# A change to a kernel

A Trainium2 kernel in raw Bass. Each change is traced through the code before it is run; then its result is given, and at the end why.

## The kernel

This version passes the check below. Parts that the changes do not touch are left out, as marked.

~~~python
from contextlib import ExitStack
import concourse.bass as bass
from concourse import mybir
F32 = mybir.dt.float32
BF16 = mybir.dt.bfloat16
I32 = mybir.dt.int32
U32 = mybir.dt.uint32
ALU = mybir.AluOpType
ACT = mybir.ActivationFunctionType
AX = mybir.AxisListType.X
P = 128
EPS = 1e-5
EPS_DEN = 1e-6
RSQRT_MAGIC = float(0x5F3759DF)
def live(index, count):
    return not isinstance(index, int) or 0 <= index < count
def at_least(eng, sem, count):
    if not isinstance(count, int) or count > 0:
        eng.wait_ge(sem, count)
def run_steps(eng, body, first, lo, hi, last, unroll, ring):
    assert (hi - lo) % unroll == 0 and unroll % ring == 0
    for s in range(first, lo):
        body(s, s % ring)
    with eng.Fori(0, (hi - lo) // unroll) as i:
        for s in range(lo, lo + unroll):
            body(i * unroll + s, s % ring)
    for s in range(hi, last):
        body(s, s % ring)
def run_quads(eng, body, first, lo, hi, last):
    assert (hi - lo) % 2 == 0
    for q in range(first, lo):
        for k in range(4):
            body(q, k, q % 2)
    with eng.Fori(0, (hi - lo) // 2) as i:
        for q in range(lo, lo + 2):
            for k in range(4):
                body(i * 2 + q, k, q % 2)
    for q in range(hi, last):
        for k in range(4):
            body(q, k, q % 2)
def tiles(first, count=1):
    return bass.ds(first, count) if not isinstance(first, int) else slice(first, first + count)
def flat(ap):
    return ap.rearrange("p a b -> p (a b)")
class Series:
    def __init__(self, eng, sem, base):
        self.eng, self.sem, self.count = eng, sem, base
    def done(self, ins):
        ins.then_inc(self.sem, 1)
        self.count = self.count + 1
    def wait(self):
        at_least(self.eng, self.sem, self.count)
def rstd_steps(nc, series, st, width, scratch, rs, nm):
    mean_even, sq_even, mean_odd, sq_odd = st[1], st[2], st[4], st[5]
    ve, y, t, mean2 = scratch
    tensor, scalar, fused = nc.vector.tensor_tensor, nc.vector.tensor_scalar, nc.vector.scalar_tensor_tensor
    series.wait()
    yield series.done(tensor(t, mean_even, mean_odd, ALU.subtract))
    yield series.done(tensor(ve, sq_even, sq_odd, ALU.add))
    yield series.done(tensor(mean2, mean_even, mean_odd, ALU.add))
    series.wait()
    yield series.done(scalar(ve, ve, 1.0 / width, EPS, ALU.mult, ALU.add))
    yield series.done(fused(out=t, in0=t, scalar=0.25, in1=t, op0=ALU.mult, op1=ALU.mult))
    series.wait()
    yield series.done(tensor(ve, ve, t, ALU.add))
    series.wait()
    yield series.done(scalar(t.bitcast(I32), ve.bitcast(I32), 1, None, ALU.logical_shift_right))
    series.wait()
    yield series.done(scalar(y.bitcast(I32), t.bitcast(I32), -1.0, RSQRT_MAGIC, ALU.mult, ALU.add))
    for k in range(3):
        series.wait()
        yield series.done(tensor(t, y, y, ALU.mult))
        series.wait()
        yield series.done(fused(out=t, in0=t, scalar=-0.5, in1=ve, op0=ALU.mult, op1=ALU.mult))
        series.wait()
        yield series.done(fused(out=rs if k == 2 else y, in0=t, scalar=1.5, in1=y, op0=ALU.add, op1=ALU.mult))
    series.wait()
    yield fused(out=nm, in0=mean2, scalar=-0.5, in1=rs, op0=ALU.mult, op1=ALU.mult)
RSTD_STEPS = 17
BIAS_AT = 14
NORMS_IN_STEP = (6, 6, 6)
ALLOC_STEPS = 17
def finish(steps):
    for ins in steps:
        pass
    return ins
def build(nc, x, wq, wk, wv, wo, bq, bk, bv, bo, w_router_t, gate_up, down, w_gate_t, w_up_t, w_down_t, out):
    B, S, D = x.shape
    NH = 16
    HD = D // NH
    E = w_router_t.shape[1]
    F = w_gate_t.shape[1]
    FC = F // P
    NTOK = B * S
    NT = NTOK // P
    TPB = S // P
    ST = (NTOK + E * (P - 1)) // P
    GT = 4
    NG = NT // GT
    QUADS = -(-ST // 4)
    GD = GT * D
    KVW = NH * HD * HD
    CW = D + NH
    assert D == P and TPB == 2 and NT % GT == 0
    RW = 2 * D + 4
    SCALE, SHIFT, TOKEN = 2 * D, 2 * D + 1, 2 * D + 2
    x_dram = x.rearrange("b s d -> (b s) d").rearrange("(t p) d -> p t d", p=P)
    out_rows = out.rearrange("b s d -> (b s) d")
    sorted_rows = nc.dram_tensor("sorted_rows", (ST * P, RW), F32, kind="Internal").ap()
    sorted_tiles = sorted_rows.rearrange("(j p) d -> p j d", p=P)
    cleared_rows = sorted_rows.rearrange("(p j) d -> p j d", p=P)
    with ExitStack() as ctx:
        def sb(name, shape, dt=F32):
            return ctx.enter_context(nc.sbuf_tensor(name, shape, dt))
        def sem(name):
            return ctx.enter_context(nc.semaphore(name))
        col_index = sb("col_index", [P, P])
        row_index = sb("row_index", [P, 1])
        row_start = sb("row_start", [P, 1])
        ident = sb("ident", [P, P])
        upto = sb("upto", [P, P])
        ones = sb("ones", [P, E])
        before_bf = sb("before_bf", [P, P], BF16)
        ones_bf = sb("ones_bf", [P, P], BF16)
        from_last = sb("from_last", [P, E])
        row_index_less = sb("row_index_less", [P, 1])
        head_start = sb("head_start", [P, CW])
        in_head = sb("in_head", [P, CW])
        head_mask = sb("head_mask", [P, CW])
        wait_taker = sb("wait_taker", [P, 1])
        w_qkv = sb("w_qkv", [P, 3 * D])
        w_o = sb("w_o", [P, D])
        w_r = sb("w_r", [P, E])
        w_g = sb("w_g", [P, F])
        w_u = sb("w_u", [P, F])
        w_d = sb("w_d", [P, FC, D])
        w_exp = sb("w_exp", [P, E, 2 * F])
        w_exp_down = sb("w_exp_down", [P, E, FC, D])
        bias = sb("bias", [P, 4 * D])
        bias_left = sb("bias_left", [P, 4 * D])
        bias_part = sb("bias_part", [P, 3, 4 * D], BF16)
        bias_rows = sb("bias_rows", [P, 4 * D], BF16)
        rows = sb("rows", [P, ST, RW])
        stats = sb("stats", [P, NT, 6])
        rs1 = sb("rs1", [P, NT])
        nm1 = sb("nm1", [P, NT])
        scratch1 = sb("scratch1", [P, 4, NT])
        xn = sb("xn", [P, 2, D])
        xnT = sb("xnT", [P, 2, D])
        neg = sb("neg", [P, 2, 2 * D])
        ex = sb("ex", [P, 2, 2 * D])
        rl = sb("rl", [P, 2, 2 * D])
        qk = sb("qk", [P, 4, 2 * D])
        vv = sb("vv", [P, 2, CW])
        qT = sb("qT", [P, D])
        carry = sb("carry", [P, CW])
        carried = sb("carried", [P, CW])
        kv = sb("kv", [P, 4, KVW])
        zq = sb("zq", [P, D])
        den = sb("den", [P, NH])
        rden = sb("rden", [P, NH])
        prod = sb("prod", [P, KVW])
        num = sb("num", [P, D])
        att = sb("att", [P, 2, D])
        attT = sb("attT", [P, D])
        rstd2 = sb("rstd2", [P, 2, GT * (NG + 1)])
        nmean2 = sb("nmean2", [P, 2, GT * (NG + 1)])
        stats2 = sb("stats2", [P, 2, GT, 6])
        scratch2 = sb("scratch2", [P, 4, 2, GT])
        ya = sb("ya", [P, 2, GD])
        xm = sb("xm", [P, 2, GD])
        xmT = sb("xmT", [P, 2, GD])
        silu_g = sb("silu_g", [P, FC, GD])
        hT = sb("hT", [P, FC, GD])
        top = sb("top", [P, 2, GT])
        first_top = sb("first_top", [P, GT])
        is_top = sb("is_top", [P, GT, E])
        chosen = sb("chosen", [P, 2, GT, E], BF16)
        half_tanh = sb("half_tanh", [P, GT])
        score = sb("score", [P, 2, GT])
        taken = sb("taken", [P, 2, E])
        room = sb("room", [P, 2, E])
        shift = sb("shift", [P, 2, E])
        need = sb("need", [P, E], I32)
        given = sb("given", [P, E])
        shift_new = sb("shift_new", [P, E])
        shift_gain = sb("shift_gain", [P, E])
        room_left = sb("room_left", [P, E])
        shift_taken = sb("shift_taken", [P, E])
        moved = sb("moved", [P, E])
        in_new = sb("in_new", [P, GT, E])
        slot_of = sb("slot_of", [P, GT, E])
        slot = sb("slot", [P, GT])
        slot_i = sb("slot_i", [P, NT], I32)
        all_ends = sb("all_ends", [P, NG + 1, E])
        passed = sb("passed", [P, NG, E])
        tile_rank = sb("tile_rank", [P, 1])
        tile_expert = sb("tile_expert", [1, P], I32)
        xs = sb("xs", [P, 2, D])
        xsT = sb("xsT", [P, 2, D])
        w_now = sb("w_now", [P, 2, 2 * F])
        silu_e = sb("silu_e", [P, 2, F])
        hT_e = sb("hT_e", [P, 2, F])
        stats3 = sb("stats3", [P, 4, 6])
        scratch3 = sb("scratch3", [P, 4, 4])
        rstd3 = sb("rstd3", [P, 2, 4])
        nmean3 = sb("nmean3", [P, 2, 4])
        yn = sb("yn", [P, 4, D])
        token_i = sb("token_i", [P, ST], I32)
        pair = [ctx.enter_context(nc.psum_tensor(f"banks{2 * i}", [P, 1024], F32)) for i in range(4)]
        bank = [pair[i // 2][:, 512 * (i % 2):512 * (i % 2 + 1)] for i in range(8)]
        CHUNKS = [(0, 4), (4, 12), (12, NT)]
        s_x = [sem(f"x_loaded{i}") for i in range(len(CHUNKS))]
        s_w = sem("attention_weights_loaded")
        s_bias = sem("bias_loaded")
        s_w2 = sem("ffn_weights_loaded")
        s_wexp = sem("expert_weights_loaded")
        s_iota = sem("indices_written")
        s_const = sem("constants_written")
        s_zero = sem("zeros_written")
        s_cleared = sem("sorted_rows_cleared")
        s_setup = sem("setup_steps")
        s_bias_clear = sem("bias_rows_cleared")
        s_bias_part = sem("bias_parts_made")
        s_bias_left = sem("bias_left_made")
        s_mask_series = sem("mask_steps")
        s_bias_rows = sem("bias_rows_written")
        s_norm1 = sem("norm1_ready")
        s_xn = sem("xn_ready")
        s_xn_t = sem("xn_transposed")
        s_xnT = sem("xnT_ready")
        s_qkv = sem("qkv_projected")
        s_neg = sem("negative_parts_ready")
        s_elu = sem("elu_halves_ready")
        s_v = sem("v_ready")
        s_qk = sem("qk_ready")
        s_kv = sem("kv_ready")
        s_z = sem("z_summed")
        s_q_t = sem("q_transposed")
        s_qT = sem("qT_ready")
        s_carried = sem("carry_multiplied")
        s_c_out = sem("carried_stored")
        s_s = sem("state_summed")
        s_chain = sem("attention_steps")
        s_recip = sem("denominator_inverted")
        s_att = sem("att_ready")
        s_att_t = sem("att_transposed")
        s_attT = sem("attT_ready")
        s_y = sem("y_projected")
        s_y_out = sem("y_stored")
        s_series2 = sem("norm_steps2")
        s_norm2 = sem("norms2_ready")
        s_x1 = sem("residual_added")
        s_ya = sem("attention_normed")
        s_xm = sem("xm_ready")
        s_xm_t = sem("xm_transposed")
        s_xmT = sem("xmT_ready")
        s_gu = sem("shared_gate_up")
        s_silu = sem("shared_silu")
        s_h = sem("shared_h")
        s_sh = sem("shared_down")
        s_sh_out = sem("shared_stored")
        s_logit = sem("logits_ready")
        s_top = sem("top_found")
        s_route = sem("routing_steps")
        s_chosen = sem("expert_chosen")
        s_rank = sem("ranks_counted")
        s_alloc = sem("allocation_steps")
        s_slot = sem("slots_ready")
        s_tanh = sem("half_tanh_ready")
        s_score = sem("score_ready")
        s_scale = sem("scales_ready")
        s_scattered = sem("rows_scattered")
        s_tile_rank = sem("tile_ranks_ready")
        s_tile_row = sem("tile_ranks_turned")
        s_experts = sem("tile_experts_ready")
        s_quad = [sem(f"quad_loaded{i}") for i in range(4)]
        s_loaded = sem("slot_quads_loaded")
        s_xs = sem("xs_ready")
        s_xs_t = sem("xs_transposed")
        s_xsT = sem("xsT_ready")
        s_wn = sem("expert_weights_copied")
        s_gue = sem("expert_gate_up")
        s_silue = sem("expert_silu")
        s_he = sem("expert_h_ready")
        s_de = sem("expert_down")
        s_sum = sem("ffn_summed")
        s_stats3 = sem("ffn_stats_ready")
        s_series3 = sem("norm_steps3")
        s_yn = sem("ffn_normed")
        s_fin = sem("output_ready")
        s_fin_last = sem("last_outputs_ready")
        s_out = sem("output_stored")
        CH = 6
        Z_READ, S_READ = [2, 1], [3, 2]
        SN = RSTD_STEPS + 1
        EXTRA, MAINS_FROM = 2, 12
        SQ = RSTD_STEPS + 1
        NORM_STEPS = [4, 3, 2, 1]
        ADDED_BY_POOL = 4 * (QUADS - 2)
        ps_qkv = [bank[0], bank[1]]
        ps_s = [pair[1], pair[2]]
        ps_xT, ps_o = bank[6], bank[7]
        ps_t2, ps_r, ps_y2, ps_rank = bank[6], bank[0], bank[1], bank[7]
        ps_g, ps_u = [bank[2], bank[3]], [bank[4], bank[5]]
        ps_gue, ps_ye, ps_xs = [bank[2], bank[3]], [bank[0], bank[1]], bank[6]
        ps_turn = bank[5]
        block = ctx.enter_context(nc.Block())
        @block.sync
        def _(sp):
            for c, (t0, t1) in enumerate(CHUNKS):
                sp.dma_start(rows[:, t0:t1, 0:D], x_dram[:, t0:t1, :]).then_inc(s_x[c], 16)
                if c == 0:
                    for n, w in enumerate((wq, wk, wv)):
                        sp.dma_start(w_qkv[:, n * D:(n + 1) * D], w).then_inc(s_w, 16)
                    sp.dma_start(w_o[:], wo).then_inc(s_w, 16)
            sp.dma_start(w_r[:], w_router_t).then_inc(s_w2, 16)
            sp.dma_start(w_g[:], w_gate_t).then_inc(s_w2, 16)
            sp.dma_start(w_u[:], w_up_t).then_inc(s_w2, 16)
            sp.dma_start(w_d[:], w_down_t.rearrange("(c f) h -> f c h", f=P)).then_inc(s_w2, 16)
            sp.wait_ge(s_zero, 1)
            for j in range(0, ST, ST - NT):
                n = min(ST - NT, ST - j)
                sp.dma_start(cleared_rows[:, j:j + n, :], rows[:, NT:NT + n, :]).then_inc(s_cleared, 16)
            for e in range(0, E, 4):
                sp.dma_start(w_exp[:, e:e + 4, :],
                             gate_up[e:e + 4].rearrange("e h f -> h e f")).then_inc(s_wexp, 16)
                for c in range(FC):
                    sp.dma_start(w_exp_down[:, e:e + 4, c, :],
                                 down[e:e + 4, c * P:(c + 1) * P].rearrange("e f h -> f e h")).then_inc(s_wexp, 16)
            sp.wait_ge(s_scattered, 16 * NT)
            quads = [(q, min(q + 4, ST)) for q in range(0, ST, 4)]
            for n, (j0, j1) in enumerate(quads):
                if n >= 4:
                    sp.wait_ge(s_quad[n % 4], 16 * (n // 4))
                    sp.sem_inc(s_loaded, 1)
                sp.dma_start(rows[:, j0:j1, :], sorted_tiles[:, j0:j1, :]).then_inc(s_quad[n % 4], 16)
            for n in range(len(quads), len(quads) + 4):
                sp.wait_ge(s_quad[n % 4], 16 * (n // 4))
                sp.sem_inc(s_loaded, 1)
        @block.gpsimd
        def _(pool):
            whole = dict(allow_small_or_imprecise_dtypes=True)
            nc.gpsimd.iota(col_index[:], [[1, P]], 0, 0, **whole).then_inc(s_iota, 1)
            nc.gpsimd.iota(row_index[:], [[0, 1]], 0, 1, **whole).then_inc(s_iota, 1)
            nc.gpsimd.iota(row_index_less[:], [[0, 1]], 1 - HD, 1, **whole)
            nc.gpsimd.iota(head_start[:, 0:D].rearrange("p (h d) -> p h d", h=NH), [[HD, NH], [0, HD]], 0, 0, **whole)
            nc.gpsimd.iota(head_start[:, D:CW], [[HD, NH]], 0, 0, **whole).then_inc(s_iota, 1)
            nc.gpsimd.iota(row_start[:], [[0, 1]], 0, P, **whole).then_inc(s_iota, 1)
            nc.gpsimd.memset(rows[:, NT:ST, :], 0.0).then_inc(s_zero, 1)
            nc.gpsimd.iota(rows[:, 0:NT, TOKEN], [[-P, NT]], NTOK, -1, **whole)
            nc.gpsimd.memset(rows[:, 0:NT, TOKEN + 1], 0.0)
            nc.gpsimd.memset(bias_rows[:], 0.0).then_inc(s_bias_clear, 1)
            def step1(t, u):
                pool.wait_ge(s_elu, 2 * (t + 1))
                at_least(pool, s_att, t - 3)
                nc.gpsimd.tensor_tensor(qk[:, u, :], ex[:, u % 2, :], rl[:, u % 2, :], ALU.add).then_inc(s_qk, 1)
                pool.wait_ge(s_qk, t + 1)
                pool.wait_ge(s_v, t + 1)
                at_least(pool, s_s, t - 2)
                k = qk[:, u, D:2 * D].rearrange("p (h o d) -> p h o d", h=NH, o=1).to_broadcast([P, NH, HD, HD])
                v = vv[:, u % 2, 0:D].rearrange("p (h m o) -> p h m o", h=NH, o=1).to_broadcast([P, NH, HD, HD])
                nc.gpsimd.tensor_tensor(kv[:, u, :].rearrange("p (h m d) -> p h m d", h=NH, m=HD),
                                        k, v, ALU.mult).then_inc(s_kv, 1)
            run_steps(pool, step1, 0, 4, 28, NT, 8, 4)
            for g in range(NG):
                u = g % 2
                own = slice(GT * g, GT * (g + 1))
                pool.wait_ge(s_tanh, g + 1)
                nc.gpsimd.tensor_scalar(score[:, u, :], half_tanh[:], 0.5, 0.5,
                                        ALU.mult, ALU.add).then_inc(s_score, 1)
                pool.wait_ge(s_score, g + 1)
                pos = slice(GT * (g + 1), GT * (g + 2))
                nc.gpsimd.tensor_tensor(rows[:, own, SCALE], rstd2[:, 0, pos], score[:, u, :],
                                        ALU.mult).then_inc(s_scale, 1)
                nc.gpsimd.tensor_tensor(rows[:, own, SHIFT], nmean2[:, 0, pos], score[:, u, :],
                                        ALU.mult).then_inc(s_scale, 1)
                pool.wait_ge(s_scale, 2 * g + 2)
                pool.wait_ge(s_sh_out, g + 1)
                pool.wait_ge(s_slot, g + 1)
                if g == 0:
                    pool.wait_ge(s_cleared, 16 * len(range(0, ST, ST - NT)))
                for t in range(GT * g, GT * (g + 1)):
                    nc.gpsimd.indirect_dma_start(
                        out=sorted_rows, out_offset=bass.IndirectOffsetOnAxis(ap=slot_i[:, t:t + 1], axis=0),
                        in_=rows[:, t, :], in_offset=None).then_inc(s_scattered, 16)
            for j in range(ST + 1):
                if j < ADDED_BY_POOL:
                    r = flat(rows[:, j:j + 1, 0:D])
                    pool.wait_ge(s_yn, j + 1)
                    nc.gpsimd.tensor_tensor(r, r, yn[:, j % 4, :], ALU.add).then_inc(s_fin, 1)
                if j > 0:
                    if j <= ADDED_BY_POOL:
                        pool.wait_ge(s_fin, j)
                    else:
                        pool.wait_ge(s_fin_last, j - ADDED_BY_POOL)
                    nc.gpsimd.indirect_dma_start(
                        out=out_rows, out_offset=bass.IndirectOffsetOnAxis(ap=token_i[:, j - 1:j], axis=0),
                        in_=rows[:, j - 1, 0:D], in_offset=None,
                        bounds_check=NTOK - 1, oob_is_err=False).then_inc(s_out, 16)
            pool.wait_ge(s_out, 16 * ST)
        @block.scalar
        def _(act):
            for n, b in enumerate((bq, bk, bv, bo)):
                act.dma_start(bias[:, n * D:(n + 1) * D],
                               b.rearrange("(o d) -> o d", o=1).to_broadcast([P, D])).then_inc(s_bias, 16)
            def bias_row(n):
                if n:
                    act.wait_ge(s_bias_left, n)
                nc.scalar.copy(bias_part[:, n, :], (bias_left if n else bias)[:]).then_inc(s_bias_part, 1)
                act.wait_ge(s_bias_part, n + 1)
                row = slice(32 * n, 32 * n + 1)
                nc.scalar.copy(bias_rows[row, :], bias_part[row, n, :]).then_inc(s_bias_rows, 1)
            act.wait_ge(s_bias, 64)
            act.wait_ge(s_bias_clear, 1)
            bias_row(0)
            bias_row(1)
            def step1(t, u):
                if live(t + 4, NT):
                    at = t + 4
                    act.wait_ge(s_norm1, len(CHUNKS) if not isinstance(t, int) else
                                1 + max(c for c, (t0, _) in enumerate(CHUNKS) if t0 <= at))
                    at_least(act, s_xn_t, t + 3)
                    nc.scalar.activation(xn[:, u % 2, :], flat(rows[:, tiles(at), 0:D]), ACT.Identity,
                                         bias=nm1[:, tiles(at)], scale=rs1[:, tiles(at)]).then_inc(s_xn, 1)
                if live(t + 3, NT):
                    act.wait_ge(s_xn_t, t + 4)
                    at_least(act, s_qkv, t + 2)
                    if u % 2 and live(t, NT):
                        act.wait_ge(s_q_t, t + 1)
                    nc.scalar.copy(xnT[:, (u + 3) % 2, :], ps_xT[:, 0:D]).then_inc(s_xnT, 1)
                if isinstance(t, int) and t == -3:
                    bias_row(2)
                if u % 2 and live(t, NT):
                    act.wait_ge(s_q_t, t + 1)
                    at_least(act, s_carried, t - 1)
                    nc.scalar.copy(qT[:], ps_xT[:, D:2 * D]).then_inc(s_qT, 2)
                if live(t - 2, NT):
                    act.wait_ge(s_att_t, t - 1)
                    at_least(act, s_y, t - 2)
                    nc.scalar.copy(attT[:], ps_o[:, 0:D]).then_inc(s_attT, 1)
                if live(t + 2, NT):
                    act.wait_ge(s_qkv, t + 3)
                    at_least(act, s_qk, t + 1)
                    nc.scalar.activation(neg[:, u % 2, :], ps_qkv[u % 2][:, 0:2 * D], ACT.Relu, scale=-1.0).then_inc(s_neg, 1)
                    nc.scalar.activation(rl[:, u % 2, :], ps_qkv[u % 2][:, 0:2 * D], ACT.Relu).then_inc(s_elu, 1)
                    act.wait_ge(s_neg, t + 3)
                    nc.scalar.activation(ex[:, u % 2, :], neg[:, u % 2, :], ACT.Exp, scale=-1.0).then_inc(s_elu, 1)
                    at_least(act, s_kv, t + 1)
                    nc.scalar.copy(vv[:, u % 2, 0:D], ps_qkv[u % 2][:, 2 * D:3 * D]).then_inc(s_v, 1)
                if live(t - 2, NT):
                    act.wait_ge(s_y, t - 1)
                    nc.scalar.copy(flat(rows[:, tiles(t - 2), D:2 * D]), ps_o[:, D:2 * D]).then_inc(s_y_out, 1)
                if u % 2 and live(t, NT):
                    act.wait_ge(s_carried, t + 1)
                    at_least(act, s_att, t - 1)
                    nc.scalar.copy(carried[:], ps_xT[:, 2 * D:2 * D + CW]).then_inc(s_c_out, 2)
            def step2(s, u):
                if live(s, NG):
                    for f in range(FC):
                        act.wait_ge(s_gu, 2 * s + 1 + f)
                        at_least(act, s_h, 2 * s - 1 + f)
                        nc.scalar.activation(silu_g[:, f, :], ps_g[f][:], ACT.Silu).then_inc(s_silu, 1)
                if live(s + 1, NG):
                    act.wait_ge(s_xm_t, s + 2)
                    at_least(act, s_logit, s)
                    nc.scalar.copy(xmT[:, (u + 1) % 2, :], ps_t2[:]).then_inc(s_xmT, 1)
                if live(s + 3, NG):
                    act.wait_ge(s_norm2, s + 4)
                    for k in range(GT):
                        c = tiles(GT * (s + 3) + k)
                        ins = nc.scalar.activation(
                            ya[:, (u + 1) % 2, k * D:(k + 1) * D], flat(rows[:, c, D:2 * D]),
                            ACT.Identity, bias=nmean2[:, 1, c], scale=rstd2[:, 1, c])
                        if k % 2:
                            ins.then_inc(s_ya, 1)
                if live(s + 2, NG):
                    act.wait_ge(s_norm2, s + 4)
                    at_least(act, s_xm_t, s + 1)
                    for k in range(GT):
                        c = tiles(GT * (s + 3) + k)
                        ins = nc.scalar.activation(
                            xm[:, u % 2, k * D:(k + 1) * D], flat(rows[:, tiles(GT * (s + 2) + k), 0:D]),
                            ACT.Identity, bias=nmean2[:, 0, c], scale=rstd2[:, 0, c])
                    ins.then_inc(s_xm, 1)
                if live(s, NG):
                    act.wait_ge(s_top, s + 1)
                    at_least(act, s_score, s)
                    nc.scalar.activation(half_tanh[:], top[:, u, :], ACT.Tanh, scale=0.5).then_inc(s_tanh, 1)
                    act.wait_ge(s_sh, s + 1)
                    nc.scalar.copy(rows[:, tiles(GT * s, GT), D:2 * D],
                                   ps_y2[:].rearrange("p (t d) -> p t d", d=D)).then_inc(s_sh_out, 1)
            run_steps(act, step1, -4, 4, 28, NT - 2, 8, 4)
            step2(-3, 1)
            step1(NT - 2, 2)
            step1(NT - 1, 3)
            step2(-2, 0)
            step1(NT, 0)
            step1(NT + 1, 1)
            run_steps(act, step2, -1, 1, 5, NG, 2, 2)
# ... lines 501 to 525 left out
        def _(dve):
# ... lines 527 to 529 left out
            def stats_of(t0, t1):
                for t in range(t0, t1):
                    yield nc.vector.bn_stats(stats[:, t, :], rows[:, t, 0:D])
            def norm_chunk(c, series):
                r = slice(*CHUNKS[c])
                return rstd_steps(nc, series, [stats[:, r, n] for n in range(6)], D,
                                  [scratch1[:, n, r] for n in range(4)], rs1[:, r], nm1[:, r])
# ... lines 537 to 557 left out
            def left_of_bias(n):
                dve.wait_ge(s_bias_part, n + 1)
                if n:
                    dve.wait_ge(s_bias_left, n)
                nc.vector.tensor_tensor(bias_left[:], (bias_left if n else bias)[:], bias_part[:, n, :],
                                        ALU.subtract).then_inc(s_bias_left, 1)
# ... lines 564 to 581 left out
            def first_step1(t, u):
                if isinstance(t, int) and t <= 2:
                    step1(t, u, norms_of_last_chunk(t), 1)
                else:
                    step1(t, u)
            def norms_of_last_chunk(t):
                for n in range(NORMS_IN_STEP[t]):
                    ins = next(last_norms)
                    if t == 2 and n == NORMS_IN_STEP[t] - 1:
                        ins.then_inc(s_norm1, 1)
                    yield ins
            def step1(t, u, others=iter(()), between=3):
                def other(count=between):
                    for _ in range(count):
                        next(others, None)
# ... lines 597 to 654 left out
                def wide(ap):
                    return ap.rearrange("p (o e) -> p o e", o=1).to_broadcast([P, GT, E])
# ... lines 657 to 693 left out
                def h(f):
                    dve.wait_ge(s_silu, 2 * s + 1 + f)
                    at_least(dve, s_sh, s)
                    return nc.vector.tensor_tensor(hT[:, f, :], silu_g[:, f, :], ps_u[f][:], ALU.mult).then_inc(s_h, 1)
# ... lines 698 to 722 left out
            def prepare_steps(s, u):
# ... lines 724 to 745 left out
                if kinds.start < kinds.stop:
# ... lines 747 to 752 left out
                    for n, ins in enumerate(steps):
                        if n == RSTD_STEPS:
                            ins.then_inc(s_norm2, 1)
                        yield ins
            def step2(s, u):
                slots = slot_steps(s - 1, 1 - u) if live(s - 1, NG) else iter(())
                mains = h_and_choice_steps(s, u) if live(s, NG) else iter(())
                for n, ins in enumerate(prepare_steps(s, u)):
                    for _ in range(EXTRA if n == GT - 1 else 1):
                        next(slots, None)
                    if n >= MAINS_FROM and (n - MAINS_FROM) % 2 == 0:
                        next(mains, None)
                for ins in slots:
                    pass
                for ins in mains:
                    pass
# ... lines 769 to 785 left out
            def step3(q, u, parity):
                j = 4 * q + u
                def norm_step(count=1):
                    for _ in range(count):
                        next(norms3["steps"], None)
                if u == 0 and live(q - 1, QUADS):
                    n = min(4, ST - 4 * (q - 1)) if isinstance(q, int) else 4
                    norm = Series(dve, s_series3, SQ * (q - 1))
# ... lines 794 to 797 left out
                if live(j - 8, ST):
# ... lines 799 to 801 left out
                    if live(j - 12, ST):
                        dve.wait_ge(s_fin, min(j - 11, ADDED_BY_POOL) if isinstance(j, int) else j - 11)
                    nc.vector.tensor_scalar(yn[:, u, :], flat(rows[:, i, D:2 * D]), rstd3[:, parity, u:u + 1],
                                            nmean3[:, parity, u:u + 1], ALU.mult, ALU.add).then_inc(s_yn, 1)
# ... lines 806 to 818 left out
                norm_step()
                if live(j - 8, ST) and isinstance(j, int) and j - 8 >= ADDED_BY_POOL:
                    dve.wait_ge(s_yn, j - 7)
                    nc.vector.tensor_tensor(flat(rows[:, i, 0:D]), flat(rows[:, i, 0:D]), yn[:, u, :],
# ... lines 823 to 830 left out
            def norm_quad(q, n, norm, parity):
                dve.wait_ge(s_stats3, min(4 * q, ST) if isinstance(q, int) else 4 * q)
                for ins in rstd_steps(nc, norm, [stats3[:, 0:n, k] for k in range(6)], D,
                                      [scratch3[:, k, 0:n] for k in range(4)], rstd3[:, parity, 0:n],
                                      nmean3[:, parity, 0:n]):
                    last = ins
                    yield ins
                norm.done(last)
                c = tiles(4 * (q - 1), n)
                yield nc.vector.tensor_scalar(token_i[:, c], rows[:, c, TOKEN], -1.0, float(NTOK),
                                              ALU.mult, ALU.add)
            run_quads(dve, step3, -1, 3, 11, QUADS + 2)
        @block.tensor
        def _(pe):
# ... lines 845 to 899 left out
                def gate_up_of(f):
                    if live(s, NG):
                        at_least(pe, s_h, 2 * s - 1 + f)
                        nc.tensor.matmul(ps_g[f][:], w_g[:, f * P:(f + 1) * P], xmT[:, u % 2, :],
                                         start=True, stop=True)
                        nc.tensor.matmul(ps_u[f][:], w_u[:, f * P:(f + 1) * P], xmT[:, u % 2, :],
                                         start=True, stop=True).then_inc(s_gu, 1)
# ... lines 907 to 923 left out
                def rank():
                    n = GT * E
                    pick = chosen[:, u, :, :].rearrange("p k e -> p (k e)")
                    pe.wait_ge(s_chosen, s + 1)
                    nc.tensor.matmul(ps_rank[:, 0:n], before_bf[:], pick, start=True, stop=False)
                    for k in range(1, GT):
                        nc.tensor.matmul(ps_rank[:, k * E:n], ones_bf[:], pick[:, 0:n - k * E],
                                         start=False, stop=k == GT - 1)
                    for k in range(GT):
                        ins = nc.tensor.matmul(ps_rank[:, n:n + E], ones_bf[:], pick[:, k * E:(k + 1) * E],
                                               start=k == 0, stop=k == GT - 1)
                    ins.then_inc(s_rank, 1)
# ... lines 936 to 983 left out
            pe.wait_ge(s_wexp, 16 * (E // 4) * (1 + FC))
            run_quads(pe, step3, -1, 1, 9, QUADS)
_INS = ["x", "wq", "wk", "wv", "wo", "bq", "bk", "bv", "bo", "w_router_t", "gate_up", "down",
        "w_gate_t", "w_up_t", "w_down_t"]
def kernel(**inputs):
# ... lines 989 to 1002 left out
    for name in _INS:
        a = np.ascontiguousarray(laid[name])
        arrays[f"in_{name}"] = a
        args.append(nc.dram_tensor(f"in_{name}", a.shape, mybir.dt.from_np(a.dtype), kind="ExternalInput").ap())
    out = nc.dram_tensor("out_0", laid["x"].shape, F32, kind="ExternalOutput").ap()
# ... lines 1008 to 1011 left out
~~~

## The check

Each version is built for the chip and then run in the instruction-level simulator with its race detector on. The run must end, and the outputs must be finite and agree with the reference within bounds. A version can fail by a data race, a semaphore race, a deadlock, NaN or inf, wrong values, a read of memory that it has not written, or a refusal by the build. The simulator fills memory that was never written with NaN and refuses most reads of bytes that still belong to an earlier tile.

## Change 1, to the kernel above

~~~diff
--- before.py
+++ after.py
@@ -297,7 +297,7 @@
         EXTRA, MAINS_FROM = 2, 12
         SQ = RSTD_STEPS + 1
         NORM_STEPS = [4, 3, 2, 1]
-        ADDED_BY_POOL = 4 * (QUADS - 2)
+        ADDED_BY_POOL = 4 * (QUADS - 4)
         ps_qkv = [bank[0], bank[1]]
         ps_s = [pair[1], pair[2]]
         ps_xT, ps_o = bank[6], bank[7]
~~~

### Trace

1. One hunk. `ADDED_BY_POOL = 4 * (QUADS - 2)` becomes `4 * (QUADS - 4)`. It moves the split of the final residual add between the Pool loop and DVE `step3`, and so touches `rows[:, j, 0:D]`, the four slots of `yn`, and the counts of `s_fin`, `s_fin_last`, `s_yn` and `s_out`. No shape, bank or allocation changes.

2. Sizes. `run_steps(pool, step1, 0, 4, 28, NT, 8, 4)` and `run_steps(act, step2, -1, 1, 5, NG, 2, 2)` fit NT = 32, NG = 8, NTOK = 4096. E is not printed; it comes from the shape of `w_router_t`, and the expert loads step by 4. E = 16 gives ST = (4096 + 2032) // 128 = 47 and QUADS = 12. E = 8 gives ST = 39, QUADS = 10.

3. Checking E against the DVE loop `run_quads(dve, step3, -1, 3, 11, QUADS + 2)`: q = 3..10 run in `Fori` with a symbolic q, the rest with Python integers. The DVE add requires `isinstance(j, int) and j - 8 >= ADDED_BY_POOL`, so its first row must fall at q = 11 or later. In the passing code that row is 4·(QUADS − 2), reached at j = 4·QUADS, so q = QUADS. QUADS = 10 would put it inside the symbolic loop and E = 8 is excluded. With E = 16 it is q = 12, outside. At q = 11, j = 47 is not below ST = 47, which also fits the loop stopping at 11. E = 16 is therefore taken; the old constant is 40 and the new one 32.

4. Pool's share. `if j < ADDED_BY_POOL` now adds rows 0..31, each waiting `s_yn >= j + 1` and incrementing `s_fin`. First trip: row 0, `s_fin` becomes 1. Middle: row 20 makes it 21. Last: row 31 makes it 32.

5. DVE's share. Should DVE now add rows 32..46? Row 32 belongs to j = 40, q = 10, u = 0. That q is inside `Fori`: the body receives `i * 2 + q`, which is not an int, so the condition is false when the loop is traced. Rows 32, 33, 34 and 35 (j = 40..43) are all at q = 10, and none is added. At q = 11, j = 44..47 are ints, and j − 8 = 36..39 pass the test. q = 12 adds 40..43 and q = 13 adds 44..46. DVE performs 4 + 4 + 3 = 11 adds, while Pool skipped 15 rows.

6. Can DVE itself block? Its reuse wait is `dve.wait_ge(s_fin, ... else j - 11)`. In the loop the largest is j = 43, value 32, and `s_fin` ends at 32. At q = 11 the int branch gives `min(33, 32)` = 32. All are met. Slots of `yn` for rows 32..35 have no reader left, so rewriting them for 36..39 overtakes no read; later slots are read and rewritten by DVE, as the old tail did for its rows.

7. Pool's waits after row 31. At j = 33, `elif`-side `pool.wait_ge(s_fin_last, j - ADDED_BY_POOL)` asks for 1. At j = 43 it asks for 11, at j = 44 for 12, at j = 47 for 15. The line that increments `s_fin_last` follows the printed DVE add and lies in the omitted lines; with the printed Pool wait counting from 1 per row, it is one increment per DVE add. Eleven adds give 11. The wait for 12 at j = 44 can never be met.

8. Before that point: j = 33 stores row 32 once the add of row 36 has arrived, so rows 32..35 would be stored without their FFN term. These are finite wrong values, but the comparison needs the run to end. The stores come after a later DVE add; the printed adds write rows 36 upward, and no printed write conflicts with those four reads. `s_fin_last` keeps a single producer on an in-order queue, so no semaphore race follows.

9. The end: Pool stops at j = 44, rows 43..46 are not stored, `pool.wait_ge(s_out, 16 * ST)` is not reached, and DVE has nothing left that could increment `s_fin_last`. Omitted parts of `step3` are not needed for the count beyond one increment per add.

10. Weighing: the hang follows on every schedule if QUADS = 12; the wrong rows are masked by it. Only QUADS of 13 or more would keep the first DVE row out of the loop. The forecast is a run that never ends, with Pool waiting on `s_fin_last`.

Verdict before the run: it deadlocks (chance of passing: 4 in 100).

### Result

The version deadlocked.

~~~text
DeadlockException: Deadlock detected!
simulate(): machine quiescent with 5 timeline(s) still parked — deadlock:
  The program has branches, so an instruction said to be still to come may never run.
  Core 0: PL is stuck at I-682 (RegisterMove, just before kernel.py:397): last_outputs_ready (Sem184) is 11 and must be >= 12. Everything found on this core that adds to it has run; DVE I-4761 (TensorTensor, kernel.py:822) is the last in program order.
  Core 0: PE is stuck at I-6292 (EventSemaphore, just after kernel.py:979): barrier_Pool_Activation_PE_DVE_SP_release (Sem97) is 0 and must be >= 1. PL I-6299 (EventSemaphore) would add 4, but comes 11 instructions after I-682, where PL is stuck.
  Core 0: DVE is stuck at I-6294 (EventSemaphore, just after kernel.py:822): barrier_Pool_Activation_PE_DVE_SP_release (Sem97) is 0 and must be >= 1. PL I-6299 (EventSemaphore) would add 4, but comes 11 instructions after I-682, where PL is stuck.
  Core 0: SP is stuck at I-6296 (EventSemaphore): barrier_Pool_Activation_PE_DVE_SP_release (Sem97) is 0 and must be >= 1. PL I-6299 (EventSemaphore) would add 4, but comes 11 instructions after I-682, where PL is stuck.
  Core 0: ACT is stuck at I-6290 (EventSemaphore, just after kernel.py:521): barrier_Pool_Activation_PE_DVE_SP_release (Sem97) is 0 and must be >= 1. PL I-6299 (EventSemaphore) would add 4, but comes 11 instructions after I-682, where PL is stuck.
~~~

## Trying a fix

Steps 5 and 7 already found this fault: `last_outputs_ready` at 11, needed at 12 by PL, is `s_fin_last` lacking the adds of rows 32..35. Ending the DVE loop at q = 9 makes q = 10 a Python integer and restores them.

~~~diff
--- before.py
+++ after.py
@@ -840,5 +840,5 @@
                 yield nc.vector.tensor_scalar(token_i[:, c], rows[:, c, TOKEN], -1.0, float(NTOK),
                                               ALU.mult, ALU.add)
-            run_quads(dve, step3, -1, 3, 11, QUADS + 2)
+            run_quads(dve, step3, -1, 3, 9, QUADS + 2)
         @block.tensor
         def _(pe):
~~~

The loop then covers q = 3..8, an even count, and q = 9..13 are unrolled with the same parities. DVE adds rows 32..46, fifteen in all, matching the last Pool wait for 15. Waits on `s_fin` stay at most 32, and reuse of `yn` follows the old tail's order. The left-out lines of `step3` are the remaining risk, but they already run with integers at both ends, so a pass is likely. Chance of passing: 93 in 100.

The patched version passed the check.

The passing run confirms that DVE now supplies the increments up to Pool's last wait; the patched version was not run on a chip. The patch cures the fault and keeps the change whole. It gives up one trip of DVE's `Fori`, whose quads q = 9 and 10 are now unrolled. The forecast's view of the left-out lines of `step3` was an assumption, which the pass bears out.

## Why change 1 failed

The first row that DVE owns must fall at a q which `run_quads` passes as a Python integer: ADDED_BY_POOL / 4 + 2 must not be below the loop's upper bound. The rule comes from the code's `isinstance(j, int)` test. Before the change that q was 12, past the bound 11. A chip would hang as well: the Trainium skill's page on debugging hangs lists unsatisfiable semaphore waits as a cause.

The trace in hindsight. The forecast of a deadlock was right, and steps 5 and 7 decided it.

Step 3's "E = 16 is therefore taken" rests on a guess: E = 12, with ST = 43 and QUADS = 11, passes its test too. There DVE would add 7 rows against a need of 15, also a hang. The message's count settles ST = 36 + 11 = 47. Step 2's NT and NG were fitted likewise.

Step 7 relied on a left-out increment of `s_fin_last`; the message's DVE TensorTensor and the pass of the patched version bear it out. Its "`elif`-side" is a slip that changes nothing: that wait stands under a plain `else:`. The wrong values that step 8 expects for rows 32 to 35 were not run to a comparison; the patched version adds those rows on DVE.

To carry over. When a constant moves work between engines, check that the receiving engine emits it at every index it now owns, especially where an `isinstance(j, int)` test drops it inside a `Fori` body, and count its increments against the consumer's last wait.
